# A change to a kernel

A Trainium2 kernel in raw Bass. Each change is traced through the code before it is run; then its result is given, and at the end why.

## The inputs

The reference program's inputs, by name, type and shape:

~~~text
L0_attn_x: float32 [2, 1024, 128]
L0_attn_miu_x: float32 [1, 1, 128]
L0_attn_lambda_: float32 [5, 1, 1, 128]
L0_attn_A_lora: float32 [128, 160]
L0_attn_B_lora: float32 [5, 32, 128]
L0_attn_td_miu: float32 [1, 1, 128]
L0_attn_td_A: float32 [128, 64]
L0_attn_td_B: float32 [64, 128]
L0_attn_u: float32 [2, 64]
L0_attn_Wr: float32 [128, 128]
L0_attn_Wk: float32 [128, 128]
L0_attn_Wv: float32 [128, 128]
L0_attn_Wg: float32 [128, 128]
L0_attn_Wo: float32 [128, 128]
L0_attn_gn_gamma: float32 [128]
L0_attn_gn_beta: float32 [128]
L0_ffn_router_w: float32 [128, 16]
L0_ffn_w1: float32 [16, 128, 256]
L0_ffn_b1: float32 [16, 256]
L0_ffn_w2: float32 [16, 256, 128]
L0_ffn_b2: float32 [16, 128]
L0_c: float32 [2, 128]
L0_wmod: float32 [128, 768]
L1_attn_Wq: float32 [128, 512]
L1_attn_Wk: float32 [128, 512]
L1_attn_Wv: float32 [128, 512]
L1_attn_Wo: float32 [512, 128]
L1_ffn_gate_w: float32 [8, 128]
L1_ffn_w1: float32 [8, 128, 704]
L1_ffn_w2: float32 [8, 704, 128]
L1_ffn_w3: float32 [8, 128, 704]
L1_c: float32 [2, 128]
L1_wmod: float32 [128, 768]
~~~

## The kernel

This version passes the check below. Parts that the changes do not touch are left out, as marked.

~~~python
from contextlib import ExitStack
import numpy as np
import concourse.bass as bass
from concourse import mybir
F32 = mybir.dt.float32
I32 = mybir.dt.int32
U32 = mybir.dt.uint32
ALU = mybir.AluOpType
ACT = mybir.ActivationFunctionType
AX = mybir.AxisListType
P = 128
BATCH, SEQ, C = 2, 1024, 128
# ... lines 13 to 15 left out
RW_HEADS, RW_DIM = 2, 64
LORA = 32
MIXES = 5
TD_RANK = 64
LEAF = 32
GN_EPS = 1e-5 * RW_HEADS
# ... lines 22 to 39 left out
def shape_constants():
    i = np.arange(P)
    row, col = i[:, None], i[None, :]
# ... lines 43 to 46 left out
    parts["head2"] = (row // RW_DIM == col // RW_DIM)
# ... lines 48 to 51 left out
    s, t = row % LEAF, np.arange(LEAF)[None, :]
# ... lines 53 to 63 left out
    at, cols = {}, 0
    for name, a in parts.items():
        at[name] = (cols, cols + a.shape[1])
        cols += a.shape[1]
    return at, np.concatenate([np.asarray(a, np.float32) for a in parts.values()], axis=1)
CONST_AT, _ = shape_constants()
CONST_COLS = max(b for _, b in CONST_AT.values())
def bass_adaln_stack(nc, t, out):
    ctx = ExitStack()
    with ctx:
        def sb(name, shape, dt=F32):
            return ctx.enter_context(nc.sbuf_tensor(name, shape, dt))
        def sem(name):
            return ctx.enter_context(nc.semaphore(name))
# ... lines 78 to 87 left out
        quad = ctx.enter_context(nc.psum_tensor("quad", [P, 4, 512], F32))
        bank = [quad[:, i, :] for i in range(4)]
        bank.append(None)
        pair = ctx.enter_context(nc.psum_tensor("pair", [P, 1024], F32))
        bank[4] = ctx.enter_context(nc.psum_tensor("bank6", [P, 512], F32))
# ... lines 93 to 100 left out
        t["moe1_acc"] = nc.dram_tensor("moe1_acc", (BATCH * SEQ + P, C), F32, kind="Internal").ap()
# ... lines 102 to 110 left out
        with nc.cleanup_on_exit():
            rwkv_phase(nc, t, const, x_bc, eps_pow, mod_col, mod_row, bank, pair, cst, W0T, s_w0, mv0, rstd0, W1, s_w1, W2,
                       s_w2, sbw[:, 0], h_all, blank, s_fill)
        halves = [pair[:, 0:512], pair[:, 512:1024]]
        with nc.sbuf_tensor("hT_all", [P, TILES, P], F32) as hT_all:
            with nc.cleanup_on_exit():
                expert_phase(nc, t, x_sb, h_all, eps_pow, mod_row, mod_col, bank + halves, cst, hT_all)
            with nc.cleanup_on_exit():
                layer1_phase(nc, t, x_sb, x_bc, eps_pow, sbw[:, 1], mod_row, quad, bank, pair, cst, hT_all, W1, s_w1,
                             W2, s_w2, s_fill, blank, out)
def rwkv_parameters(t):
    return {
        "lamb": ([P, MIXES], t["lambda_cols"]),
# ... lines 124 to 128 left out
        "a_lora": ([P, MIXES * LORA], t["L0_attn_A_lora"]),
        "b_pad": ([P, MIXES, C], t["b_lora_rows"].rearrange("f k n -> k f n")),
# ... lines 131 to 134 left out
def setup_phase(nc, t, const, x_sb, eps_pow, mod_col, mod_row, sbw, bank, cst, W0T, s_w0, mv, rstd,
                blank):
    with ExitStack() as ctx:
        def sb(name, shape, dt=F32):
            return ctx.enter_context(nc.sbuf_tensor(name, shape, dt))
# ... lines 140 to 189 left out
        def _(dve):
# ... lines 191 to 207 left out
            for layer in range(2):
                dve.wait_ge(s_rows, layer + 1)
                rows = bank[1 + layer][:, :].rearrange("p (g b n) -> p g b n", g=2, b=BATCH)
# ... lines 211 to 213 left out
                dve.tensor_scalar(sgn[:, layer], rows, 0.0, 2.0, ALU.is_ge, ALU.mult).then_inc(s_clamp, 1)
# ... lines 215 to 224 left out
                dve.tensor_scalar(sbw[:, layer, 0], srows[:, 0], 0.0, None, ALU.add).then_inc(s_clamp, 1)
                dve.tensor_scalar(sbw[:, layer, 1], srows[:, 1], 1.0, None, ALU.add).then_inc(s_clamp, 1)
            dve.wait_ge(s_clamp, 11)
            dve.wait_ge(s_colv, 4)
        @block.tensor
        def _(pe):
            pe.wait_ge(s_silu, 3)
            pe.wait_ge(s_wmod, 16)
            for layer in range(2):
                for n, part in enumerate((0, 1, 3, 4)):
                    at = (layer * 4 + n) * 2
                    last = pe.matmul(bank[0][:, at:at + 2], wmod[:, layer, part * C:(part + 1) * C],
                                     silu_c[:, layer, :], start=True, stop=True)
            last.then_inc(s_cols, 1)
            for layer in range(2):
                for g, part in enumerate((2, 5)):
                    for b in range(BATCH):
                        at = (g * 2 + b) * C
                        pe.matmul(bank[1 + layer][:, at:at + C], silu_c[:, layer, b:b + 1].to_broadcast([P, P]),
                                  wmod[:, layer, part * C:(part + 1) * C], start=True, stop=True)
                for k, part in enumerate((3, 4)):
                    for b in range(BATCH):
                        at = (k * 2 + b) * C
                        last = pe.matmul(bank[3 + layer][:, at:at + C], silu_c[:, layer, b:b + 1].to_broadcast([P, P]),
                                         wmod[:, layer, part * C:(part + 1) * C], start=True, stop=True)
                last.then_inc(s_rows, 1)
def rwkv_phase(nc, t, const, x_bc, eps_pow, mod_col, mod_row, bank, pair, cst, W0T, s_w0, mv, rstd, W1, s_w1, W2, s_w2, sbw,
               h_all, blank, s_fill):
    with ExitStack() as ctx:
        def sb(name, shape, dt=F32):
            return ctx.enter_context(nc.sbuf_tensor(name, shape, dt))
        def sem(name):
            return nc.alloc_semaphore(name)
        N = BATCH * P
        lamb, miu, td_miu, bonus, gamma, beta = (W0T[n] for n in ("lamb", "miu", "td_miu", "bonus", "gamma", "beta"))
        a_lora, b_pad, td_a, td_b, wT = (W0T[n] for n in ("a_lora", "b_pad", "td_a", "td_b", "wT"))
        xn = sb("xn", [P, BATCH, C])
        hT = sb("hT", [P, BATCH, P + 1])
        dxa = sb("dxa", [P, BATCH, P])
        xm = sb("xm", [P, BATCH, P])
        lh = sb("lh", [P, N])
        lh4 = sb("lh4", [LORA, N])
        xx = sb("xx", [P, MIXES, BATCH, P])
        tw = sb("tw", [TD_RANK, N])
        ew = sb("ew", [P, N])
        rl1 = [sb(f"rl{m}", [P, N]) for m in range(1, LEVELS + 1)]
        kl1 = [sb(f"kl{m}", [P, N]) for m in range(1, LEVELS + 1)]
        tot1 = [sb(f"tot{m}", [P, N >> m]) for m in range(1, LEVELS + 1)]
        rls = [[sb(f"rl0_{q}", [P, N])] + rl1 for q in range(2)]
        kls = [[sb(f"kl0_{q}", [P, N])] + kl1 for q in range(2)]
        tots = [[sb(f"tot0_{q}", [P, N])] + tot1 for q in range(2)]
        rd = sb("rd", [P, N])
        kd = sb("kd", [P, N])
        vs = [sb(f"v_sb{q}", [P, BATCH, C]) for q in range(2)]
        eg = sb("eg", [P, N])
        gT = sb("gT", [P, N])
        prod = sb("prod", [P, 4, 160])
        leafs = sb("leafs", [P, 4, LEAF])
        att = sb("att", [P, 4, P])
        ktm = sb("ktm", [P, BATCH, P])
        state = sb("state", [P, BATCH, P])
        kv = sb("kv", [P, BATCH, P])
        gst = sb("gst", [P, 4, 6])
        gmv = sb("gmv", [P, 4, 2])
        grs = sb("grs", [P, 4])
        yn = sb("yn", [P, BATCH, C])
        zT = sb("zT", [P, BATCH, P])
        gated = sb("gated", [P, BATCH, C])
        s_zero = sem("s_zero")
        s_xn = sem("s_xn")
        s_xt = sem("s_xt")
        s_ht = sem("s_ht")
        s_dxa = sem("s_dxa")
        s_xm = sem("s_xm")
        s_lora = sem("s_lora")
        s_lh = sem("s_lh")
        s_mix = sem("s_mix")
        s_scaled = sem("s_scaled")
        s_xx = sem("s_xx")
        s_proj = sem("s_proj")
        s_td = sem("s_td")
        s_tw = sem("s_tw")
        s_ew = sem("s_ew")
        s_evac = sem("s_evac")
        s_diag = sem("s_diag")
        s_r = sem("s_r")
        s_k = sem("s_k")
        s_tot = sem("s_tot")
        s_rc = sem("s_rc")
        s_leafmm = sem("s_leafmm")
        s_prod = sem("s_prod")
        s_leaf = sem("s_leaf")
        s_att = sem("s_att")
        s_off = sem("s_off")
        s_ktT = sem("s_ktT")
        s_ktm = sem("s_ktm")
        s_kv = sem("s_kv")
        s_state = sem("s_state")
        s_gn = sem("s_gn")
        s_grs = sem("s_grs")
        s_yn = sem("s_yn")
        s_zt = sem("s_zt")
        s_z = sem("s_z")
        s_zg = sem("s_zg")
        s_o = sem("s_o")
        s_gate = sem("s_gate")
        s_gated = sem("s_gated")
        s_gT = sem("s_gT")
        s_iter = sem("s_iter")
        h_bc = h_all[:, :, :].rearrange("p (b c) n -> p b c n", b=BATCH)
        nst = sb("nst", [P, BATCH, 6])
        nmv = sb("nmv", [P, BATCH, 2])
        nrstd = sb("nrstd", [P, BATCH])
        s_nst, s_nrstd, s_nmod = sem("s_nst"), sem("s_nrstd"), sem("s_nmod")
        block = ctx.enter_context(nc.Block())
        flat = "p b n -> p (b n)"
        lv = [mm for mm in range(LEVELS)]
        def halves(a, m):
            return a[:, :].rearrange("p (k h e) -> p k h e", h=2, e=1 << m)
        def per(a, m):
            return a[:, :].rearrange("p (k h) -> p k h", h=2)
        @block.sync
        def _(sp):
            for n in "qkv":
                sp.dma_start(W1[n][:, :], t["L1_attn_W" + n]).then_inc(s_w1, 16)
            sp.dma_start(W1["o"][:, :, :], t["L1_attn_Wo"].rearrange("(j p) n -> p j n", p=P)).then_inc(s_w1, 16)
            w2e = W2[:, :].rearrange("p (e n) -> p e n", e=E1_LIVE)
            for u in range(3):
                a, w = u * 2 * P, min(2 * P, F1 - u * 2 * P)
                for k, n in enumerate(("w1", "w3")):
                    sp.dma_start(w2e[:, :, 2 * a + k * w:2 * a + (k + 1) * w],
                                 t["moe_" + n][:, :, a:a + w].rearrange("e k n -> k e n")).then_inc(s_w2, 16)
            for e in range(E1_LIVE):
                sp.dma_start(w2e[:, e, 2 * F1:2 * F1 + FULL1 * C].rearrange("p (f n) -> p f n", f=FULL1), t["moe_w2"][e, 0:FULL1 * P, :].rearrange("(f p) n -> p f n", p=P))\
                    .then_inc(s_w2, 16)
            sp.dma_start(w2e[0:TAIL1, :, 2 * F1 + FULL1 * C:], t["moe_w2"][:, FULL1 * P:F1, :].rearrange("e p n -> p e n"))\
                .then_inc(s_w2, 16)
            sp.dma_start(t["moe1_slots"].rearrange("(q p) n -> p q n", p=P),
                         blank[:, None, :].to_broadcast([P, SLOTS1 // P, PAY])).then_inc(s_fill, 16)
        LOADS = 16 * len(W0T)
        def start(eng, i):
            if not isinstance(i, int) or i:
                eng.wait_ge(s_state, i * 3)
            eng.wait_ge(s_gT, i + 1)
        def steps(eng, front, step, tail):
            front()
            step(0, 0, True, False)
            for j in range(0, CHUNKS // 2 - 1):
                step(j * 2 + 1, 1, True, True)
                step(j * 2 + 2, 0, True, True)
            step(CHUNKS - 1, 1, False, True)
            for part in tail:
                part(CHUNKS - 1, 1)
        @block.vector
        def _(dve):
            dve.wait_ge(s_w0, LOADS)
            dve.memset(state[:, :, :], 0.0).then_inc(s_zero, 1)
            dve.memset(att[:, :, :], 0.0).then_inc(s_zero, 1)
            dve.memset(hT[:, :, P:P + 1], 0.0).then_inc(s_zero, 1)
            dve.wait_ge(s_zero, 3)
            def norm(n):
                dve.tensor_copy(hT[:, :, 0:1], hT[:, :, P:P + 1]).then_inc(s_xn, 1)
                for b in range(BATCH):
                    dve.tensor_scalar(xn[:, b, :], x_bc[:, b, bass.ds(n, 1), :],
                                      mv[:, bass.ds(n + b * CHUNKS, 1), 0:1], rstd[:, bass.ds(n + b * CHUNKS, 1)],
                                      ALU.subtract, ALU.mult).then_inc(s_xn, 1)
            def lora_input(n):
                dve.wait_ge(s_dxa, n + 1)
                dve.scalar_tensor_tensor(out=xm[:, :, :], in0=dxa[:, :, :], scalar=miu[:, 0:1], in1=hT[:, :, 1:],
# ... lines 394 to 401 stand in the diff
                                             op0=ALU.add, op1=ALU.mult).then_inc(s_scaled, 1)
            def gate(n):
                dve.scalar_tensor_tensor(out=gT[:, :], in0=eg[:, :], scalar=1.0, in1=bank[0][:, N:2 * N], op0=ALU.add,
                                         op1=ALU.mult).then_inc(s_gate, 1)
            def front():
                norm(0)
                lora_input(0)
                mix(0)
            y = bank[5][:, 0:N].rearrange("p (u n) -> p u n", u=4)
            def statistics(n, q):
                for u in range(4):
                    dve.bn_stats(gst[:, u, :], y[:, u, :]).then_inc(s_gn, 1)
                dve.wait_ge(s_gn, n * 8 + 4)
                dve.nop(nofuse=True)
                for u in range(4):
                    dve.bn_aggr(gmv[:, u, :], gst[:, u, :]).then_inc(s_gn, 1)
            def normalise(n, q):
                dve.wait_ge(s_grs, n * 2 + 2)
                for u in range(4):
                    dve.tensor_scalar(yn[:, u // 2, (u % 2) * RW_DIM:(u % 2 + 1) * RW_DIM], y[:, u, :], gmv[:, u, 0:1],
                                      grs[:, u:u + 1], ALU.subtract, ALU.mult).then_inc(s_yn, 1)
            def output(n, q):
                dve.wait_ge(s_o, n + 1)
                dve.wait_ge(s_iter, n + 1)
                dve.scalar_tensor_tensor(out=gated[:, :, :], in0=bank[4][:, 0:N].rearrange("p (b n) -> p b n", b=BATCH),
                                         scalar=0.5, in1=mod_row[:, 0, 0], op0=ALU.mult, op1=ALU.mult)\
                    .then_inc(s_gated, 1)
            def moe_input(n, q):
                dve.wait_ge(s_iter, n + 2)
                for b in range(BATCH):
                    dve.bn_stats(nst[:, b, :], x_bc[:, b, bass.ds(n, 1), :]).then_inc(s_nst, 1)
                dve.wait_ge(s_nst, n * 4 + 2)
                dve.nop(nofuse=True)
                for b in range(BATCH):
                    dve.bn_aggr(nmv[:, b, :], nst[:, b, :]).then_inc(s_nst, 1)
                dve.wait_ge(s_nst, n * 4 + 4)
                for b in range(BATCH):
                    dve.scalar_tensor_tensor(out=h_bc[:, b, bass.ds(n, 1), :], in0=x_bc[:, b, bass.ds(n, 1), :],
                                             scalar=nmv[:, b, 0:1], in1=sbw[:, 1, b:b + 1, :], op0=ALU.subtract,
                                             op1=ALU.mult).then_inc(s_nmod, 1)
# ... lines 442 to 447 left out
            def step(i, q, prepare, tail):
                rl, kl, tot = rls[q], kls[q], tots[q]
# ... lines 450 to 454 left out
                rh, kh = halves(rl[0], 0), halves(kl[0], 0)
# ... lines 456 to 459 left out
                for m in lv:
# ... lines 461 to 466 left out
                    dve.tensor_tensor(halves(rl[m + 1], m)[:, :, 1], halves(rl[m], m)[:, :, 1],
# ... lines 468 to 479 left out
                scores = pair[:, :].rearrange("p (u n) -> p u n", u=4)
# ... lines 481 to 484 left out
                dve.tensor_reduce(leafs[:, :, :], prod[:, :, :].rearrange("p u (l n) -> p u n l", n=LEAF), AX.X,
                                  ALU.add).then_inc(s_leaf, 1)
                dve.wait_ge(s_leaf, i + 1)
                for k in range(4):
                    rows = slice(k * LEAF, (k + 1) * LEAF)
                    dve.tensor_copy(att[rows, :, rows], leafs[rows, :, :]).then_inc(s_att, 1)
# ... lines 491 to 501 left out
        def _(pool):
            pool.sem_inc(s_iter, 1)
            def difference(n):
                pool.wait_ge(s_ht, n * 2 + 2)
                pool.wait_ge(s_xn, n * 3 + 1)
                pool.tensor_tensor(dxa[:, :, :], hT[:, :, 0:P], hT[:, :, 1:], ALU.subtract).then_inc(s_dxa, 1)
            def mix(n):
                for f in range(MIXES):
                    pool.wait_ge(s_scaled, n * MIXES + (f + 1))
                    pool.tensor_tensor(xx[:, f], xx[:, f], hT[:, :, 1:], ALU.add).then_inc(s_xx, 1)
# ... lines 512 to 532 left out
                pool.tensor_scalar(nrstd[:, :], nmv[:, :, 1], LN_EPS, None, ALU.add).then_inc(s_nrstd, 1)
                pool.wait_ge(s_nrstd, n * 2 + 1)
                pool.tensor_tensor(nrstd[:, :], nrstd[:, :], eps_pow[:, 0:BATCH], ALU.pow).then_inc(s_nrstd, 1)
            def step(i, q, prepare, tail):
                kl, tot = kls[q], tots[q]
                start(pool, i)
                for m in lv:
                    if m:
                        pool.wait_ge(s_tot, i * LEVELS + m)
                        pool.wait_ge(s_k, i * LEVELS + m)
                        pool.wait_ge(s_rc, i * 2 * LEVELS + 2 * m)
                    pool.tensor_tensor(halves(kl[m + 1], m)[:, :, 0], halves(kl[m], m)[:, :, 0],
                                       per(tot[m], m)[:, :, 1:2].to_broadcast([P, N >> (m + 1), 1 << m]),
                                       ALU.mult).then_inc(s_k, 1)
                    if prepare and m == 1:
                        difference(i + 1)
                    if tail and m == 0:
                        deviation(i - 1, 1 - q)
                    if tail and m == 2:
                        gated_heads(i - 1, 1 - q)
                if tail:
                    add(i - 1, 1 - q)
                if prepare:
                    mix(i + 1)
                if tail:
                    moe_deviation(i - 1, 1 - q)
            steps(pool, front, step, (deviation, gated_heads, add, moe_deviation))
            pool.wait_ge(s_iter, CHUNKS + 1)
        @block.scalar
        def _(act):
            act.wait_ge(s_w0, LOADS)
            def modulate(n):
                act.wait_ge(s_xt, n + 1)
                act.wait_ge(s_xn, n * 3 + 1)
                for b in range(BATCH):
                    act.activation(hT[:, b, 1:], bank[1][:, b * P:(b + 1) * P], ACT.Identity,
                                   bias=mod_col[:, 0, 0, b:b + 1], scale=mod_col[:, 0, 1, b:b + 1]).then_inc(s_ht, 1)
            def lora_tanh(n):
                act.wait_ge(s_lora, n + 1)
                act.activation(lh[:, :], bank[1][:, 0:N], ACT.Tanh).then_inc(s_lh, 1)
                act.activation(lh4[:, :], bank[1][0:LORA, N:2 * N], ACT.Tanh).then_inc(s_lh, 1)
            def decay_tanh(n):
                act.wait_ge(s_td, n * 2 + 1)
                act.activation(tw[:, :], bank[1][0:TD_RANK, 0:N], ACT.Tanh).then_inc(s_tw, 1)
            def take_k_v(n, q):
                act.wait_ge(s_proj, n * 3 + 1)
                act.activation(kls[q][0][:, :], bank[2][:, 0:N], ACT.Copy).then_inc(s_evac, 1)
                act.activation(vs[q][:, :, :], bank[2][:, N:2 * N].rearrange("p (b n) -> p b n", b=BATCH),
                               ACT.Copy).then_inc(s_evac, 1)
            def take_decay_r_g(n, q):
                act.wait_ge(s_td, n * 2 + 2)
                act.activation(ew[:, :], bank[1][:, N:2 * N], ACT.Exp, bias=td_miu[:, 0:1]).then_inc(s_ew, 1)
                act.wait_ge(s_ew, n * 2 + 1)
                act.activation(tots[q][0][:, :], ew[:, :], ACT.Exp, scale=-1.0).then_inc(s_ew, 1)
                act.wait_ge(s_proj, n * 3 + 2)
                act.activation(rls[q][0][:, :], bank[3][:, 0:N], ACT.Copy).then_inc(s_evac, 1)
                act.wait_ge(s_proj, n * 3 + 3)
                act.activation(eg[:, :], bank[0][:, N:2 * N], ACT.Tanh, scale=0.5).then_inc(s_gT, 1)
            def front():
                modulate(0)
                lora_tanh(0)
                decay_tanh(0)
                take_k_v(0, 0)
                take_decay_r_g(0, 0)
            def scale_heads(n, q):
                act.wait_ge(s_zt, n + 1)
                act.activation(zT[:, :, :], bank[4][:, N:2 * N].rearrange("p (b n) -> p b n", b=BATCH), ACT.Identity,
                               bias=beta[:, 0:1], scale=gamma[:, 0:1]).then_inc(s_z, 1)
            def step(i, q, prepare, tail):
                rl, kl = rls[q], kls[q]
                start(act, i)
                for m in lv:
                    if m:
                        act.wait_ge(s_r, i * LEVELS + m)
                        act.wait_ge(s_k, i * LEVELS + m)
                        act.wait_ge(s_rc, i * 2 * LEVELS + 2 * m)
                    act.activation(halves(rl[m + 1], m)[:, :, 0], halves(rl[m], m)[:, :, 0],
                                   ACT.Copy).then_inc(s_rc, 1)
                    act.activation(halves(kl[m + 1], m)[:, :, 1], halves(kl[m], m)[:, :, 1],
                                   ACT.Copy).then_inc(s_rc, 1)
                    if prepare and m == 0:
                        modulate(i + 1)
                    if tail and m == 1:
                        scale_heads(i - 1, 1 - q)
                    if prepare and m == 3:
                        lora_tanh(i + 1)
                act.wait_ge(s_ktT, i + 1)
                act.activation(ktm[:, :, :], bank[4][:, 0:N].rearrange("p (b n) -> p b n", b=BATCH),
                               ACT.Copy).then_inc(s_ktm, 1)
                if prepare:
                    decay_tanh(i + 1)
                    take_k_v(i + 1, 1 - q)
                scores = pair[:, :].rearrange("p (u n) -> p u n", u=4)
                act.wait_ge(s_leaf, i + 1)
                act.activation(att[0:64, :, 64:128], scores[0:64, :, 160:224], ACT.Copy).then_inc(s_off, 1)
                act.activation(att[0:32, :, 32:64], scores[0:32, :, 224:256], ACT.Copy).then_inc(s_off, 1)
                act.activation(att[64:96, :, 96:128], scores[64:96, :, 224:256], ACT.Copy).then_inc(s_off, 1)
                if prepare:
                    take_decay_r_g(i + 1, 1 - q)
            steps(act, front, step, (scale_heads,))
        @block.tensor
        def _(pe):
            pe.wait_ge(s_w0, LOADS)
            def transpose_x(n):
                pe.wait_ge(s_xn, n * 3 + 3)
                for b in range(BATCH):
                    last = pe.transpose(bank[1][:, b * P:(b + 1) * P], xn[:, b, :], cst("ident"))
                last.then_inc(s_xt, 1)
            def lora(n):
                pe.wait_ge(s_xm, n + 1)
                pe.matmul(bank[1][:, 0:N], a_lora[:, 0:P], xm[:, :, :].rearrange(flat), start=True, stop=True)
                pe.matmul(bank[1][0:LORA, N:2 * N], a_lora[:, P:P + LORA], xm[:, :, :].rearrange(flat),
# ... lines 645 to 658 stand in the diff
                          stop=True).then_inc(s_td, 1)
                pe.wait_ge(s_xx, n * MIXES + 3)
                pe.matmul(bank[2][:, 0:N], wT[:, 0, :], xx[:, 1].rearrange(flat), start=True, stop=True)
                for b in range(BATCH):
                    last = pe.matmul(bank[2][:, N + b * P:N + (b + 1) * P], xx[:, 2, b, :], wT[:, 1, :], start=True,
                                     stop=True)
                last.then_inc(s_proj, 1)
                pe.wait_ge(s_tw, n + 1)
                pe.matmul(bank[1][:, N:2 * N], td_b[:, :], tw[:, :], start=True, stop=True).then_inc(s_td, 1)
                pe.wait_ge(s_xx, n * MIXES + 4)
                pe.matmul(bank[3][:, 0:N], wT[:, 2, :], xx[:, 3].rearrange(flat), start=True,
                          stop=True).then_inc(s_proj, 1)
                pe.wait_ge(s_xx, n * MIXES + 5)
                pe.matmul(bank[0][:, N:2 * N], wT[:, 3, :], xx[:, 4].rearrange(flat), start=True,
                          stop=True).then_inc(s_proj, 1)
            def front():
                transpose_x(0)
                lora(0)
                mix(0)
                project(0)
            def leaf_scores(slot, k_op, r_op):
                for u in range(4):
                    h, b = u // 2, u % 2
                    rows = slice(h * RW_DIM, (h + 1) * RW_DIM)
                    for k in range(4):
                        cols = slice(b * P + k * LEAF, b * P + (k + 1) * LEAF)
                        pe.matmul(pair[k * LEAF:(k + 1) * LEAF, u * 256 + slot * LEAF:u * 256 + (slot + 1) * LEAF],
                                  k_op[rows, cols], r_op[rows, cols], start=True, stop=True,
                                  tile_position=(h * RW_DIM, k * LEAF))
            def transpose_heads(n, q):
                pe.wait_ge(s_yn, n * 4 + 4)
                for b in range(BATCH):
                    last = pe.transpose(bank[4][:, N + b * P:N + (b + 1) * P], yn[:, b, :], cst("ident"))
                last.then_inc(s_zt, 1)
            def keep_busy(count):
                for _ in range(count):
                    pe.matmul(bank[4][:, 0:N], cst("ident"), const[:, 0:N], start=True, stop=True)
            def output(n, q):
                pe.wait_ge(s_zg, n + 1)
                for b in range(BATCH):
                    last = pe.matmul(bank[4][:, b * P:(b + 1) * P], zT[:, b, :], wT[:, 4, :], start=True, stop=True)
                last.then_inc(s_o, 1)
            def step(i, q, prepare, tail):
                rl, kl, v_sb = rls[q], kls[q], vs[q]
                if tail:
                    keep_busy(5)
                start(pe, i)
                if prepare:
                    transpose_x(i + 1)
                if tail:
                    keep_busy(2)
                pe.wait_ge(s_diag, i * 4 + 4)
                pe.nop(nofuse=True)
                leaf_scores(0, kd, rd)
                for m in (1, 2, 3, 4):
                    pe.wait_ge(s_r, i * LEVELS + m)
                    pe.wait_ge(s_k, i * LEVELS + m)
                    pe.wait_ge(s_rc, i * 2 * LEVELS + 2 * m)
                    pe.nop(nofuse=True)
                    leaf_scores(m, kl[m], rl[m])
                    if tail and m == 1:
                        keep_busy(2)
                        transpose_heads(i - 1, 1 - q)
                    if prepare and m == 2:
                        lora(i + 1)
                    if tail and m == 3:
                        output(i - 1, 1 - q)
                if prepare:
                    mix(i + 1)
                pe.wait_ge(s_r, i * LEVELS + 6)
# ... lines 729 to 745 stand in the diff
                pe.wait_ge(s_rc, i * 2 * LEVELS + 14)
                if tail:
                    pe.wait_ge(s_gated, i)
                for b in range(BATCH):
                    last = pe.transpose(bank[4][:, b * P:(b + 1) * P], kl[7][:, b * P:(b + 1) * P], cst("ident"))
                last.then_inc(s_ktT, 1)
                if prepare:
                    project(i + 1)
                pe.wait_ge(s_att, i * 4 + 4)
                pe.wait_ge(s_off, i * 3 + 3)
                for b in range(BATCH):
                    pe.matmul(bank[5][:, b * P:(b + 1) * P], rl[7][:, b * P:(b + 1) * P], state[:, b, :],
                              start=True, stop=False, skip_group_check=True)
                    for h in range(RW_HEADS):
                        pe.matmul(bank[5][:, b * P + h * RW_DIM:b * P + (h + 1) * RW_DIM], att[:, h * BATCH + b, :],
                                  v_sb[:, b, h * RW_DIM:(h + 1) * RW_DIM], start=False, stop=True,
                                  skip_group_check=True)
                pe.wait_ge(s_ktm, i + 1)
                for b in range(BATCH):
                    last = pe.matmul(bank[5][:, N + b * P:N + (b + 1) * P], ktm[:, b, :], v_sb[:, b, :], start=True,
                                     stop=True, skip_group_check=True)
                last.then_inc(s_kv, 1)
            steps(pe, front, step, (transpose_heads, output))
def expert_phase(nc, t, x_sb, h_all, eps_pow, mod_row, mod_col, bank, cst, hT_all):
    with ExitStack() as ctx:
        def sb(name, shape, dt=F32):
            return ctx.enter_context(nc.sbuf_tensor(name, shape, dt))
        def sem(name):
            return nc.alloc_semaphore(name)
        GROUP = 4
        NG = TILES // GROUP
        DEPTH = len(bank)
        HALF = DEPTH // 2
        ROUNDS = SLOT_TILES // DEPTH
        FILLS = SLOTS * C // (P * 1024)
        router = sb("router", [P, E0])
        zero = sb("zero", [P, 1024])
# ... lines 783 to 868 left out
        def _(pool):
# ... lines 870 to 882 left out
            for g in range(NG):
                part = slice(g * GROUP, (g + 1) * GROUP)
# ... lines 885 to 911 left out
        def _(dve):
# ... lines 913 to 927 left out
            flat = "p e c -> p (e c)"
            dve.tensor_tensor_scan(incl[:, :, :].rearrange(flat), cst("restart"), oh[:, :, :].rearrange(flat), 0.0,
# ... lines 930 to 982 left out
            for g in range(NG):
# ... lines 984 to 990 left out
                part = slice(g * GROUP, (g + 1) * GROUP)
# ... lines 992 to 1063 left out
def layer1_phase(nc, t, x_sb, x_bc, eps_pow, sbw, mod_row, quad, bank, pair, cst, hT_all, W, s_w1, W2, s_w2, s_fill,
                 blank, out):
    with ExitStack() as ctx:
        def sb(name, shape, dt=F32):
            return ctx.enter_context(nc.sbuf_tensor(name, shape, dt))
# ... lines 1069 to 1073 left out
        D = HL_DIM
# ... lines 1075 to 1087 left out
        proj, token, left, right = pair[:, 0:512], pair[:, 512:1024], bank[4], bank[5]
# ... lines 1089 to 1150 left out
        up, most, rest = bank[0:3], bank[3], pair[:, 0:2 * P]
        turned = pair[:, 512:512 + P]
# ... lines 1153 to 1161 left out
        def live(i, k, d, last=UNITS):
# ... lines 1163 to 1178 left out
        def routed(i, k, at):
            if k % PER != at:
                return None
            m = i + k // PER - (1 if at >= 3 else 2)
            return m if not isinstance(m, int) or m >= 0 else None
        def head(h):
            return slice(h * D, (h + 1) * D)
        WIDTH = (2 * P, 2 * P, F1 - 4 * P)
        @block.tensor
        def _(pe):
# ... lines 1189 to 1202 left out
            def project(i, k):
# ... lines 1204 to 1206 left out
                cols = slice(j * P, (j + 1) * P)
# ... lines 1208 to 1238 left out
            def products(i, k):
# ... lines 1240 to 1242 left out
                if live(i, k, 1):
                    q = unit(i, k, 1)[1]
                    for a in range(2):
                        for h in H:
                            last = pe.matmul(quad[:, h, a * P:(a + 1) * P], qk[q][head(h), 1 - a, :],
                                             qk[q][head(h), a, :], start=True, stop=True, tile_position=(h * D, 0))
                if live(i, k, -1):
                    q = unit(i, k, -1)[1]
                    pe.wait_ge(s_ac, now + 1)
                    for h in H:
                        last = pe.matmul(quad[:, h, 2 * P:3 * P], qk[q][head(h), 0, :], aT[q][head(h), :], start=True,
                                         stop=True, tile_position=(h * D, 0))
                if last is not None:
                    last.then_inc(s_row, 1)
            def from_states(i, k):
# ... lines 1258 to 1263 left out
                if live(i, k, 0):
                    for h in H:
                        pe.matmul(left[head(h), 0:P], states[k][head(h), 2 * D:3 * D], qk[k][head(h), 1, :],
                                  start=True, stop=False, tile_position=(h * D, h * D), skip_group_check=True)
                if live(i, k, -2):
                    q = unit(i, k, -2)[1]
                    for part, of in ((2, aT[q][:, :]), (1, qk[q][:, 0, :])):
                        for h in H:
                            pe.matmul(left[head(h), P:2 * P], states[q][head(h), part * D:(part + 1) * D],
                                      of[head(h), :], start=(part == 2 and not live(i, k, 0)), stop=False,
                                      tile_position=(h * D, h * D), skip_group_check=True)
                if live(i, k, 0):
# ... lines 1276 to 1281 left out
                    for h in H:
                        pe.matmul(right[head(h), 0:P], states[k][head(h), 0:D], qk[k][head(h), 0, :], start=True,
                                  stop=False, tile_position=(h * D, h * D), skip_group_check=True)
# ... lines 1285 to 1292 left out
            def from_chunk(i, k):
                new, old = masked[(k - 1) % 4], masked[(k - 3) % 4]
                if live(i, k, 0):
                    for h in H:
                        last = pe.matmul(left[head(h), 0:P], vt[k][:, head(h)], new[:, h, P:2 * P], start=False,
                                         stop=True, tile_position=(0, h * D), skip_group_check=True)
                if live(i, k, -2):
                    q = unit(i, k, -2)[1]
                    for h in H:
                        pe.matmul(left[head(h), P:2 * P], vt[q][:, head(h)], new[:, h, 2 * P:3 * P], start=False,
                                  stop=False, tile_position=(0, h * D), skip_group_check=True)
                    for h in H:
                        last = pe.matmul(left[head(h), P:2 * P], kg[q][:, 1, head(h)], old[:, h, 0:P], start=False,
                                         stop=True, tile_position=(0, h * D), skip_group_check=True)
# ... lines 1307 to 1311 left out
                if live(i, k, 0):
                    for h in H:
                        last = pe.matmul(right[head(h), 0:P], kg[k][:, 0, head(h)], new[:, h, 0:P], start=False,
                                         stop=True, tile_position=(0, h * D), skip_group_check=True)
                if live(i, k, -2, LAST):
                    q = unit(i, k, -2)[1]
                    for h in H:
                        pe.matmul(right[head(h), P:P + 2 * D], kqt[q][:, 0, head(h)], kg[q][:, :, head(h)],
                                  start=False, stop=True, tile_position=(0, h * D), skip_group_check=True)
                    for h in H:
                        last = pe.matmul(right[head(h), P + 2 * D:P + 3 * D], kqt[q][:, 1, head(h)],
                                         vt[q][:, head(h)], start=False, stop=True, tile_position=(0, h * D),
# ... lines 1324 to 1490 left out
        def _(dve):
# ... lines 1492 to 1565 left out
            def step(i, k):
# ... lines 1567 to 1581 left out
                for at, part in ((3, stats), (4, centre), (5, normalise), (7, logits), (0, top2)):
                    m = routed(i, k, at)
# ... lines 1584 to 1638 left out
            def hidden(i, k, u):
                dve.wait_ge(f_sa, (i * U + k) * 3 + (u + 1))
                at, w = u * 2 * P, WIDTH[u]
                dve.tensor_tensor(hh[k][:, at:at + w], sa[u][:, 0:w], up[u][:, w:2 * w], ALU.mult).then_inc(f_hh, 1)
# ... lines 1643 to 1776 left out
            pool.wait_ge(f_add, 16 * TILES1 + 16)
        @block.sync
        def _(sp):
            sp.dma_start(gate[:, :], t["gate_cols"]).then_inc(s_gate, 16)
            rows = t["moe1_acc"][0:BATCH * SEQ, :].rearrange("(b c p) n -> b p c n", b=BATCH, p=P)
            for i in range(0, CHUNKS):
                for b in range(BATCH):
                    sp.wait_ge(s_x, i * BATCH + (b + 1 + BATCH))
                    sp.nop(nofuse=True)
                    sp.dma_start(rows[b][:, bass.ds(i, 1), :], x_bc[:, b, bass.ds(i, 1), :]).then_inc(s_acc, 16)
            sp.wait_ge(s_table, 1)
            def rows_of(i):
                return [sp.value_load(row_of[0:1, bass.ds(i * U + k, 1)], min_val=0, max_val=SLOTS1 - P) for k in R]
            def load(k, row):
                sp.dma_start(xg[k][:, :], t["moe1_slots"][bass.ds(row, P), :]).then_inc(f_x[k], 16)
            ahead = rows_of(0)
            for q in range(2):
                sp.wait_ge(r_sent[q], CHUNKS // 2 * 64)
            for k, row in enumerate(ahead):
                load(k, row)
            for i in range(0, ROUNDS - 1):
                following = rows_of(i + 1)
                for k in R:
                    sp.wait_ge(f_y, i * U + (k + 3))
                    sp.nop(nofuse=True)
                    load(k, following[k])
            sp.wait_ge(f_add, 16 * TILES1 + 16)
            whole = "(q r) n -> q (r n)"
            sp.dma_start(out.rearrange("b s n -> (b s) n").rearrange(whole, q=P),
                         t["moe1_acc"][0:BATCH * SEQ, :].rearrange(whole, q=P)).then_inc(f_out, 16)
            sp.wait_ge(f_out, 16)
def kernel(**inputs):
    import concourse.bacc as _bacc
    from concourse.bass_utils import run_bass_kernel_spmd as _run
    a = {k: np.asarray(v) for k, v in inputs.items()}
    A = {n: a["L0_attn_" + n] for n in ("miu_x", "lambda_", "A_lora", "B_lora", "td_miu", "td_A", "td_B", "u",
                                        "Wr", "Wk", "Wv", "Wg", "Wo", "gn_gamma", "gn_beta")}
    b_rows = np.zeros((MIXES, P, C), np.float32)
    for f in range(4):
        b_rows[f, f * LORA:(f + 1) * LORA] = A["B_lora"][f]
    b_rows[4, 0:LORA] = A["B_lora"][4]
    host = {
        "const": shape_constants()[1],
        "L0_attn_x": a["L0_attn_x"],
        "c_cols": np.stack([a["L0_c"].T, a["L1_c"].T], axis=1),
        "wmod": np.stack([a["L0_wmod"], a["L1_wmod"]]),
        "miu_col": A["miu_x"].reshape(C, 1),
        "lambda_cols": A["lambda_"].reshape(MIXES, C).T,
        "td_miu_col": A["td_miu"].reshape(C, 1),
        "u_col": A["u"].reshape(C, 1),
        "gn_gamma_col": A["gn_gamma"].reshape(C, 1),
        "gn_beta_col": A["gn_beta"].reshape(C, 1),
        "L0_attn_A_lora": A["A_lora"],
        "b_lora_rows": b_rows,
        "L0_attn_td_A": A["td_A"],
        "L0_attn_td_B": A["td_B"],
        "rwkv_wT": np.stack([A[n].T for n in ("Wk", "Wv", "Wr", "Wg", "Wo")]),
    }
    w1, b1, w2 = a["L0_ffn_w1"], a["L0_ffn_b1"], a["L0_ffn_w2"]
    host["experts0"] = np.concatenate([w1, w2.reshape(E0, 2, P, C).transpose(0, 2, 1, 3).reshape(E0, P, 2 * C),
                                       b1.reshape(E0, 2, P).transpose(0, 2, 1), a["L0_ffn_b2"][:, :, None]], axis=2)
    host["L0_ffn_router_w"] = a["L0_ffn_router_w"]
    for n in ("Wq", "Wk", "Wv", "Wo"):
        host["L1_attn_" + n] = a["L1_attn_" + n]
    host["gate_cols"] = a["L1_ffn_gate_w"][:E1_LIVE].T
    for n in ("w1", "w3", "w2"):
        host["moe_" + n] = a["L1_ffn_" + n][:E1_LIVE]
    nc = _bacc.Bacc("TRN2", target_bir_lowering=False, num_devices=1)
    arrays, t = {}, {}
    for name, v in host.items():
        v = np.ascontiguousarray(v)
        arrays[f"in_{name}_dram"] = v
        t[name] = nc.dram_tensor(f"in_{name}_dram", v.shape, mybir.dt.from_np(v.dtype), kind="ExternalInput").ap()
    for name in ("slots_in", "slots_out"):
        t[name] = nc.dram_tensor(name, (SLOTS, C), F32, kind="Internal").ap()
    out = nc.dram_tensor("out_0_dram", (BATCH, SEQ, C), F32, kind="ExternalOutput").ap()
    bass_adaln_stack(nc, t, out)
    r = _run(nc, [arrays], core_ids=[0])
    return r.results[0]["out_0_dram"]
~~~

## The check

Each version is built for the chip and then run in the instruction-level simulator with its race detector on. The run must end, and the outputs must be finite and agree with the reference within bounds. A version can fail by a data race, a semaphore race, a deadlock, NaN or inf, wrong values, a read of memory that it has not written, or a refusal by the build. The simulator fills memory that was never written with NaN and refuses most reads of bytes that still belong to an earlier tile.

## Change 1, to the kernel above

~~~diff
--- before.py
+++ after.py
@@ -394,8 +394,8 @@
                                          op0=ALU.mult, op1=ALU.add).then_inc(s_xm, 1)
             def mix(n):
                 for f in range(MIXES):
-                    if f % 2 == 0:
-                        dve.wait_ge(s_mix, n * 3 + (f // 2 + 1))
+                    if f == 0:
+                        dve.wait_ge(s_mix, n + 1)
                     at = N if f == 4 else f % 2 * N
                     src = bank[(2, 3, 0)[f // 2]][:, at:at + N].rearrange("p (b n) -> p b n", b=BATCH)
                     dve.scalar_tensor_tensor(out=xx[:, f], in0=src, scalar=lamb[:, f:f + 1], in1=dxa[:, :, :],
@@ -645,14 +645,14 @@
                           start=True, stop=True).then_inc(s_lora, 1)
             def mix(n):
                 pe.wait_ge(s_lh, n * 2 + 2)
-                for f in range(4):
-                    mm = pe.matmul(bank[2 + f // 2][:, f % 2 * N:(f % 2 + 1) * N], b_pad[:, f, :], lh[:, :],
-                                   start=True, stop=True)
-                    if f % 2:
-                        mm.then_inc(s_mix, 1)
                 if not isinstance(n, int) or n:
                     pe.wait_ge(s_gate, n)
-                pe.matmul(bank[0][:, N:2 * N], b_pad[0:LORA, 4, :], lh4[:, :], start=True, stop=True).then_inc(s_mix, 1)
+                for f in (0, 2, 1, 3):
+                    rows = slice(f * LORA, (f + 1) * LORA)
+                    pe.matmul(bank[2 + f // 2][:, f % 2 * N:(f % 2 + 1) * N], b_pad[rows, f, :], lh[rows, :],
+                              start=True, stop=True, tile_position=(f * LORA, 0))
+                pe.matmul(bank[0][:, N:2 * N], b_pad[0:LORA, 4, :], lh4[:, :], start=True, stop=True,
+                          tile_position=(0, 0)).then_inc(s_mix, 1)
             def project(n):
                 pe.wait_ge(s_xx, n * MIXES + 1)
                 pe.matmul(bank[1][0:TD_RANK, 0:N], td_a[:, :], xx[:, 0].rearrange(flat), start=True,
@@ -729,17 +729,20 @@
                 pe.wait_ge(s_k, i * LEVELS + 6)
                 pe.wait_ge(s_rc, i * 2 * LEVELS + 12)
                 pe.nop(nofuse=True)
-                for u in range(4):
-                    h, b = u // 2, u % 2
-                    rows = slice(h * RW_DIM, (h + 1) * RW_DIM)
+                for b in range(BATCH):
                     for k in (0, 2):
                         s0 = b * P + k * LEAF
-                        pe.matmul(pair[k * LEAF:(k + 1) * LEAF, u * 256 + 224:u * 256 + 256],
-                                  kl[5][rows, s0:s0 + LEAF], rl[5][rows, s0 + LEAF:s0 + 2 * LEAF], start=True,
-                                  stop=True, tile_position=(h * RW_DIM, k * LEAF))
-                    last = pe.matmul(pair[0:64, u * 256 + 160:u * 256 + 224], kl[6][rows, b * P:b * P + 64],
-                                     rl[6][rows, b * P + 64:b * P + 128], start=True, stop=True,
-                                     tile_position=(h * RW_DIM, 0))
+                        for h in range(RW_HEADS):
+                            rows, at = slice(h * RW_DIM, (h + 1) * RW_DIM), (h * BATCH + b) * 256
+                            pe.matmul(pair[k * LEAF:(k + 1) * LEAF, at + 224:at + 256],
+                                      kl[5][rows, s0:s0 + LEAF], rl[5][rows, s0 + LEAF:s0 + 2 * LEAF], start=True,
+                                      stop=True, tile_position=(h * RW_DIM, k * LEAF))
+                for b in range(BATCH):
+                    for h in range(RW_HEADS):
+                        rows, at = slice(h * RW_DIM, (h + 1) * RW_DIM), (h * BATCH + b) * 256
+                        last = pe.matmul(pair[0:64, at + 160:at + 224], kl[6][rows, b * P:b * P + 64],
+                                         rl[6][rows, b * P + 64:b * P + 128], start=True, stop=True,
+                                         tile_position=(h * RW_DIM, 0))
                 last.then_inc(s_leafmm, 1)
                 pe.wait_ge(s_k, i * LEVELS + 7)
                 pe.wait_ge(s_r, i * LEVELS + 7)
~~~

### Trace

1. The hunks, in order.
 - DVE `mix`: the wait on `s_mix` happens only at `f == 0`, with target `n + 1` instead of `n * 3 + (f // 2 + 1)`. Its reads are of banks 2, 3 and 0.
 - PE `mix`: the four products into banks 2 and 3 contract 32 rows each at `tile_position=(f * LORA, 0)`, in the order 0, 2, 1, 3. The `s_gate` wait moves ahead of them, and `s_mix` rises once, on the fifth product into `bank[0][:, N:2 * N]`.
 - PE off-diagonal scores: the loops are reordered so that h alternates; kl[5]/rl[5] products come first, then kl[6]/rl[6]. They write `pair`, and `s_leafmm` stays on `last`.

2. Semaphore counts. PE now raises `s_mix` by 1 per call. Call 0 leaves 1, call 1 leaves 2, call 7 leaves 8 (SEQ/P gives 8 chunks). DVE waits for 1, 2, ..., 8. Each target is met by exactly one increment, from one engine. The printed code has no other user of `s_mix`, though some DVE lines are left out. Reads for f = 1 to 4 come after the f = 0 wait on the same strict queue.

3. Does one increment on the fifth product cover the other four? They are on different row tiles. The Trainium skill's TensorE page says that MATMULs start and end in program order, tiled ones included, so an increment on the last issued one is sound. The DVE reads of banks 2, 3 and 0 therefore follow all five writes.

4. Can the earlier `pe.wait_ge(s_gate, n)` form a cycle? For n = 1, PE needs `s_gate` ≥ 1, which DVE `gate(0)` raises. Where `gate` is called is left out. Before the change, DVE `mix(1)` needed `s_mix` = 6 for its f = 4 trip, and that increment stood behind the same `s_gate` wait. DVE's `mix` loop contains no `gate`, so `gate(0)` has to precede `mix(1)` on DVE in the version that passes. Between the old and new places of the wait PE only signalled `s_mix`, whose consumer is `mix(1)`. No edge of a new cycle appears; trip 7 has the same shape. The first trip skips the wait.

5. Are the values right? The host fills `b_rows[f, f * LORA:(f + 1) * LORA] = A["B_lora"][f]` and leaves other rows zero. For f = 2, `b_pad[64:96, 2, :]` holds all nonzero weights, and `lh[64:96, :]` holds the third tanh group, since `a_lora[:, 0:P]` gives columns 64:96 to partitions 64:96. Dropping zero rows changes no sum mathematically. The fifth keeps `b_pad[0:LORA, 4, :]` with `lh4`, both starting at partition 0.

6. Are the operands legal? Row starts are 0, 32, 64, 96, the stationary part is 32 × 128, the moving part 32 × 256, the output starts at partition 0. The tile position agrees with the operands' start partitions, and the TensorE page names row tiles (32i, 0) with K = 32. N = 256 fp32 is half a bank. Nothing here calls for a refusal on the stated rules.

7. Do the writes of banks 2, 3 and 0 overrun readers from the chunk before? ACT `take_k_v(n-1)` and `take_decay_r_g(n-1)` stand before `lora_tanh(n)` in ACT's order, and PE waits for `s_lh` ≥ n·2+2, raised by the latter. Moving f = 2 ahead of f = 1 keeps it behind that wait. DVE `gate(n-1)` reads `bank[0]`, and is covered by `s_gate`.

8. Do the five products disturb each other? Banks and row tiles, with N = 256:
 - f = 0: rows 0:32, `bank[2][:, 0:256]`.
 - f = 2: rows 64:96, `bank[3][:, 0:256]`.
 - f = 1: rows 32:64, `bank[2][:, 256:512]`.
 - f = 3: rows 96:128, `bank[3][:, 256:512]`.
 - f = 4: rows 0:32, `bank[0][:, 256:512]`.
 `quad` has four 512-column fp32 slots, one 2 KiB bank each, so f = 0 and f = 1 share a bank across all 128 partitions, as do f = 2 and f = 3.

9. Are f = 0 and f = 1 separated in time? Between them is only f = 2, on a third row tile. No wait stands between them. Distinct row tiles run concurrently, starting about 4 ns apart by the TensorE page, while 256 columns stream for over 100 ns even at the warm clock. So f = 1 starts well within f = 0. Alternating the banks in issue order separates neighbours by one issue slot, not by a completion.

10. Does queue order suffice for this pair? In-order start and finish does not prevent two streams from overlapping. The PSUM page states that different row tiles may not access one bank at the same time, that software must keep them apart, and that two such writes into one bank × quadrant raise a collision. The columns being disjoint does not help. In the old code each of the four took all 128 rows, so no two could run side by side. Here f = 0 with f = 1, and f = 2 with f = 3, are writes to one bank that nothing orders.

11. The `start=True` bits: each of the four clears its bank's bits, but each is a lone product with start and stop, so no partial sum is lost. Data of the other half stay.

12. Third hunk, same question. `at = (h * BATCH + b) * 256` equals the old `u * 256`. h = 0 gives columns 0 to 511, one bank; h = 1 gives 512 to 1023, the other. Row tiles 0 and 64 thus always write different banks. Within one h, k = 0 and k = 2 are column tiles of one row tile, going to partitions 0:32 and 64:96. The k = 0 product and the kl[6] product share row tile and partitions, so they do not form a pair of different row tiles. The set of outputs is unchanged: 8 blocks at 224:256 and 4 at 160:224.

13. Waits of the third hunk: both levels still follow `s_r`, `s_k`, `s_rc` at level 6, and `last` is still the final product, h = 1, b = 1. By step 3's order it covers the rest.

14. Weighing: counts, values, deadlock and the score reorder close. The fault that remains is step 10, present in `mix(0)` and each later call: different row tiles write one bank and all its quadrants with nothing between. The doubt is whether the check treats two writes from the one TensorE queue as a conflict; if it took queue order as enough, the version would pass, as the values are right. The forecast is a PSUM bank conflict in the first `mix`.

Verdict before the run: it fails with a data race (chance of passing: 40 in 100).

### Result

The version failed with a data race.

~~~text
PsumBankConflict: PSUM bank conflict (core 0): PE WRITE(quad) and the earlier PE WRITE(quad) both use PSUM bank 2, partitions 0-31, and nothing orders them: the earlier instruction is PE instruction #29 and engine PE is only synchronized with PE instructions through #28. PSUM collision: two Tensor Engine matmuls from different row tiles (stationary operands at SBUF partitions 0 and 32, tiling mode 32x128) write the same PSUM bank quadrant (partitions 0-127 and 0-127) without ordering. The PE array runs different row tiles of one tiling mode concurrently; on trn2 this is NRT error 1004 (PSUM_COLLISION) at 4 or more fp32 columns per matmul and silently wrong sums at 1-2 columns.
Prior Instruction I-1958 :  PE Matmult wait:S[s_lh]>=2 out=[dt.float32@quad_set+1024:[[2048, 128], [1, 256]]] in=[dt.float32@lh_set:[[256, 32], [1, 256]], dt.float32@b_pad_set:[[640, 32], [1, 128]]] start_tensor_calc=True stop_tensor_calc=True tile_size=(32, 128) tile_position=(0, 0) 
Current Instruction I-1960 :  PE Matmult out=[dt.float32@quad_set+1280:[[2048, 128], [1, 256]]] in=[dt.float32@lh_set+8192:[[256, 32], [1, 256]], dt.float32@b_pad_set+20608:[[640, 32], [1, 128]]] start_tensor_calc=True stop_tensor_calc=True tile_size=(32, 128) tile_position=(32, 0) 
~~~

## Trying a fix

Steps 9 and 10 found it: I-1958 is `f = 0` at `tile_position` (0, 0), I-1960 is `f = 1` at (32, 0), both in bank 2. `f = 2` and `f = 3` repeat it in bank 3. A completion wait between the pairs is missing; the third hunk keeps one bank per row tile.

~~~diff
--- before.py
+++ after.py
@@ -396,5 +396,5 @@
                 for f in range(MIXES):
                     if f == 0:
-                        dve.wait_ge(s_mix, n + 1)
+                        dve.wait_ge(s_mix, n * 2 + 2)
                     at = N if f == 4 else f % 2 * N
                     src = bank[(2, 3, 0)[f // 2]][:, at:at + N].rearrange("p (b n) -> p b n", b=BATCH)
@@ -649,7 +649,11 @@
                     pe.wait_ge(s_gate, n)
                 for f in (0, 2, 1, 3):
+                    if f == 1:
+                        pe.wait_ge(s_mix, n * 2 + 1)
                     rows = slice(f * LORA, (f + 1) * LORA)
-                    pe.matmul(bank[2 + f // 2][:, f % 2 * N:(f % 2 + 1) * N], b_pad[rows, f, :], lh[rows, :],
-                              start=True, stop=True, tile_position=(f * LORA, 0))
+                    mm = pe.matmul(bank[2 + f // 2][:, f % 2 * N:(f % 2 + 1) * N], b_pad[rows, f, :], lh[rows, :],
+                                   start=True, stop=True, tile_position=(f * LORA, 0))
+                    if f == 2:
+                        mm.then_inc(s_mix, 1)
                 pe.matmul(bank[0][:, N:2 * N], b_pad[0:LORA, 4, :], lh4[:, :], start=True, stop=True,
                           tile_position=(0, 0)).then_inc(s_mix, 1)
~~~

The increment on `f = 2` also covers `f = 0`, because matmuls complete in order, so `f = 1` and `f = 3` start after both. Each call now raises `s_mix` by 2: PE waits for 2n+1, met by its own earlier product, and DVE waits for 2n+2, met by the fifth. No cycle appears. The remaining risks are that the detector does not extend one increment to the earlier row tile, and a fault hidden in the reordered scores. Chance of passing: 86 in 100.

The patched version passed the check.

The pass confirms that the wait for the completion of `f = 2` orders the reported pair and the pair in bank 3, and that the detector extends that increment back to `f = 0`; the patched version was not run on a chip. It cures the fault and keeps the 32-row products. It gives up the overlap between the two pairs and the single `s_mix` increment per call, and `f = 1` also waits for `f = 2`. The reordered scores passed with it but were not tested alone.

## Why change 1 failed

The rule that decides is that different row tiles of one tiling mode may not write the same PSUM bank and quadrant at the same time, and that software must separate them. It comes from the message and the Trainium skill's PSUM page. Before the change these four products each contracted all 128 rows, so they all used one row tile.

A chip would be harmed too: the skill gives error 1004 at 4 or more fp32 columns, and these have 256 (not run).

The trace in hindsight. Steps 8 to 10 decided it, and they hold.

Step 14's doubt, whether queue order would satisfy the check, is settled: it does not. Its forecast of the first `mix` also fits the printed wait. The `f = 2` with `f = 3` pair in bank 3 has the same shape but was not reported; in the patched version the same wait separates it.

Step 4 inferred the place of the left-out call of `gate` from the version that passes, and the runs gave no deadlock. Step 3's order is what lets one increment on `f = 2` cover `f = 0`. Step 12's clearance of the score reorder agrees with the patched version, which keeps that reorder.

To carry over. When full-height matmuls become row-tiled ones, list the row tile, PSUM bank and 32-partition quadrants of each product: two products on different row tiles of one tiling mode that write the same bank and quadrant must not be left unordered; a wait for completion between them, or moving one of them to another bank, cures it. Interleaving the issue order does not separate them.
